# A change to a kernel

A Trainium2 kernel in raw Bass. Each change is traced through the code before it is run; then its result is given, and at the end why.

## The inputs

The reference program's inputs, by name, type and shape:

~~~text
x: float32 [12500, 64]
src: int32 [400000]
dst: int32 [400000]
edge_attr_64: float32 [400000, 64]
L0_gnn_W_lin: float32 [64, 64]
L0_gnn_b_lin: float32 [64]
L0_gnn_W1_agg: float32 [64, 16]
L0_gnn_W1_root: float32 [64, 16]
L0_gnn_b1: float32 [16]
L0_gnn_W2_agg: float32 [16, 64]
L0_gnn_W2_root: float32 [16, 64]
L0_gnn_b2: float32 [64]
L1_gnn_Wn: float32 [64, 64]
L1_gnn_bn: float32 [64]
L1_gnn_We1: float32 [64, 64]
L1_gnn_be1: float32 [64]
L1_gnn_We2: float32 [64, 64]
L1_gnn_be2: float32 [64]
L1_gnn_Wc: float32 [64, 64]
L1_gnn_bc: float32 [64]
L1_gnn_Wp: float32 [64, 64]
L1_gnn_bp: float32 [64]
~~~

## The kernel

This version passes the check below. Parts that the changes do not touch are left out, as marked.

~~~python
import concourse.bass as bass
import concourse.mybir as mybir
# ... lines 3 to 8 stand in the diff
P = 128
V = 12500
E = 400000
F = 64
H = 16
LOG2 = 0.6931471805599453
EPS = 1e-5
SLOTS = 25
EB = P * SLOTS
NB = E // EB
PAIRS = (SLOTS + 1) // 2
HALVES = ((0, 13), (13, SLOTS))
GROUPS = ((0, 4), (4, 7), (7, 10), (10, 13))
NG = len(GROUPS)
WIN = 128
NW = -(-V // WIN)
VP = NW * WIN
SUB = 125
NSUB = 4
# ... lines 28 to 35 stand in the diff
    with ctx:
        def sb(name, shape, dt=F32):
            return ctx.enter_context(nc.sbuf_tensor(name, shape, dt))
        def pb(name, shape):
# ... lines 40 to 49 stand in the diff
        def chunks(t):
            return t.rearrange("(c s q) f -> c q s f", s=NSUB, q=SUB)
# ... lines 52 to 56 left out
        ident = sb("ident", [P, P])
        iota_i = sb("iota_i", [P, P], I32)
        iota_row = sb("iota_row", [P, WIN])
        win_base_i = sb("win_base_i", [P, NW], I32)
# ... lines 61 to 66 stand in the diff
        w1a = sb("w1a", [F, H])
        w1r = sb("w1r", [F, H])
        w2a = sb("w2a", [H, F])
# ... lines 70 to 97 left out
        win_row = sb("win_row", [1, NB])
        visits = sb("visits", [1, 3 * NB], I32)
        src_i = [sb(f"src_i{u}", [P, SLOTS], I32) for u in range(2)]
# ... lines 101 to 110 stand in the diff
        x1 = sb("x1", [SUB, NC * NSUB, F])
        x_n = [sb(f"x_n{b}", [SUB, NSUB, F]) for b in range(2)]
        nT = [sb(f"nT{b}", [F, CH]) for b in range(2)]
        nT2 = [sb(f"nT2_{b}", [F, CH]) for b in range(2)]
# ... lines 115 to 121 stand in the diff
        st_sum = sb("st_sum", [SUB, NSUB])
        st_mean = sb("st_mean", [SUB, NSUB])
        st_var = [sb(f"st_var{b}", [SUB, NSUB]) for b in range(2)]
# ... lines 125 to 137 stand in the diff
        be2_psum = sem("be2_psum")
        setup_done = sem("setup_done")
# ... lines 140 to 146 left out
        a_out = sem("a_out")
# ... lines 148 to 157 left out
        def chunks_of(eng, *stages):
            lags = [lag for _, lag in stages]
            since = 2 * -(-(max(lags) + 2) // 2)
            to = NC - NC % 2
            def step(t, g=None):
                for stage, lag in stages:
                    if g is None and not 0 <= t - lag < NC:
                        continue
                    if g is None:
                        stage(t - lag, (t - lag) // 2, (t - lag) % 2)
                    else:
                        stage(2 * g + (t - lag), g + (t - lag) // 2, (t - lag) % 2)
            for t in range(since):
                step(t)
            with eng.Fori(since // 2, to // 2) as g:
                for b in range(2):
                    step(b, g)
            for t in range(to, NC + max(lags)):
                step(t)
        def later(c):
            return not isinstance(c, int) or c >= 2
        def wait_chunk(eng, signal, c):
            eng.wait_ge(signal, c + 1)
        def wait_freed(eng, signal, c):
            if later(c):
                eng.wait_ge(signal, c - 1)
        def wait_stored(eng, stores, c, g, b):
            if later(c):
                eng.wait_ge(stores[b], 16 * g)
# ... lines 187 to 194 stand in the diff
                for k in range(X_PARTS):
                    sp.dma_start(x1[:, k * X_TILES:(k + 1) * X_TILES, :],
# ... lines 197 to 206 stand in the diff
                pool.memset(ident[:, :], 0.0)
                pool.memset(upto[:, :], 1.0)
                pool.memset(zeros[:, :], 0.0)
                pool.memset(ones_row[:, :], 1.0)
# ... lines 211 to 216 stand in the diff
                pool.affine_select(out=ident[:, :], in_=ident[:, :], compare_op=ALU.not_equal, fill=1.0,
# ... lines 218 to 225 stand in the diff
                        pool.sem_inc(waited, 1)
                    pool.tensor_copy(x_n[b][:, :, :], x1[:, bass.ds(c * NSUB, NSUB), :]).then_inc(a_x_chunk, 1)
# ... lines 228 to 230 left out
            def _(act):
                for tile, dram in loads:
                    act.dma_start(tile, dram).then_inc(weights_in, 16)
                act.wait_ge(iotas, 1)
# ... lines 235 to 237 left out
                def x_turned(c, g, b):
                    wait_chunk(act, a_xT_psum, c)
                    act.copy(nT[b][:, :], bank[b][0:F, 0:CH]).then_inc(a_xT, 1)
                def h0(c, g, b):
                    wait_chunk(act, a_h_psum, c)
                    wait_freed(act, a_p_psum, c)
# ... lines 244 to 249 stand in the diff
                pe.wait_ge(weights_in, ALL_IN)
                def turn_x(c, g, b):
                    wait_chunk(pe, a_x_chunk, c)
                    pe.sem_inc(waited, 1)
                    for s in range(NSUB):
                        last = pe.transpose(bank[b][0:F, s * SUB:(s + 1) * SUB], x_n[b][:, s, :],
                                            ident[0:SUB, 0:SUB])
                    last.then_inc(a_xT_psum, 1)
                def h0(c, g, b):
                    wait_chunk(pe, a_xT, c)
                    pe.sem_inc(waited, 1)
                    pe.matmul(bank[2 + b][0:F, 0:CH], w_lin[:, :], nT[b][:, :], start=True,
                              stop=True).then_inc(a_h_psum, 1)
                def products(c, g, b):
                    wait_chunk(pe, a_h, c)
                    wait_freed(pe, a_out, c)
                    pe.sem_inc(waited, 1)
                    for s in range(NSUB):
                        pe.matmul(bank[4 + b][0:SUB, s * H:(s + 1) * H], nT2[b][:, s * SUB:(s + 1) * SUB],
                                  w1a[:, :], start=True, stop=True)
                    pe.matmul(bank[6 + b][0:H, 0:CH], w1r[:, :], nT2[b][:, :], start=True,
# ... lines 271 to 276 stand in the diff
                last.then_inc(ext_psum, 1)
                pe.wait_ge(ext_sb, 1)
                pe.matmul(bank[5][0:1, 0:NB], win_n[:, :], upto[0:NB, 0:NB], start=True, stop=True)
# ... lines 280 to 285 left out
            @block.vector
            def _(dve):
# ... lines 288 to 293 stand in the diff
                dve.tensor_scalar(n_bc[:, :], c_bc[:, :], -1.0, None, ALU.mult)
                dve.tensor_scalar(bc_off[:, :], c_bc[:, :], -LOG2, None, ALU.add)
                dve.tensor_scalar(be1_off[:, :], c_be1[0:F, :], -LOG2, None, ALU.add)
                dve.drain()
                dve.tensor_scalar(be1_wide[:, :], ones_blk[:, :], be1_off[:, :], None, ALU.mult)
                dve.wait_ge(dst_in, 16)
                dve.tensor_copy(dst_f[:, :, :], dst_f[:, :, :].bitcast(I32))
# ... lines 301 to 312 stand in the diff
                dve.tensor_reduce(ext_t[:, 1:2], bank[4][0:NB, P:2 * P], AX.X, ALU.max)
                dve.drain()
                dve.tensor_copy(ext_i[:, :], ext_t[:, :])
                dve.drain()
                dve.tensor_single_scalar(ext_i[:, :], ext_i[:, :], WIN.bit_length() - 1, ALU.arith_shift_right)
                dve.drain()
                dve.tensor_copy(win_lo[:, :], ext_i[:, 0:1])
                dve.tensor_copy(win_hi[:, :], ext_i[:, 1:2])
                dve.drain()
                dve.scalar_tensor_tensor(win_n[:, :], win_hi[:, :], 1.0, win_lo[:, :], ALU.add,
                                         ALU.subtract).then_inc(ext_sb, 1)
# ... lines 324 to 327 left out
                dve.drain()
# ... lines 329 to 332 left out
        def windows(eng, n, with_first):
            since = eng.value_load(visits[0:1, bass.ds(n, 1)], min_val=0, max_val=NB * NW - 1)
            to = eng.value_load(visits[0:1, bass.ds(n + NB, 1)], min_val=1, max_val=NB * NW)
            if not with_first:
# ... lines 337 to 343 stand in the diff
            hot_made = [sem(f"{tag}_hot_made{h}") for h in range(2)]
# ... lines 345 to 350 stand in the diff
                xT_psum = sem(f"{tag}_xT_psum")
                xT_made = sem(f"{tag}_xT_made")
# ... lines 353 to 363 left out
            def blocks(eng, body):
                with eng.Fori(0, NB // 2) as g:
                    for u in range(2):
                        body(2 * g + u, g, u)
                body(NB - 1, NB // 2, 0)
# ... lines 369 to 380 stand in the diff
                    def body(n, g, u):
# ... lines 382 to 388 stand in the diff
                            ).then_inc(gathered[u], 16)
                    blocks(pool, body)
                @block.tensor
                def _(pe):
                    pe.sem_inc(block_used, 2)
                    if with_edges:
                        pe.sem_inc(e_used, 2)
                    pe.sem_inc(hot_used[0], 1)
                    pe.sem_inc(hot_used[1], 1)
                    def transposes(n, g, u, q):
# ... lines 399 to 401 left out
                        for k in range(a, b):
                            last = pe.transpose(pX[q % 2][:, (k - a) * P:(k - a + 1) * P],
                                                x_e[u][:, k * P:(k + 1) * P], ident[:, :])
                        last.then_inc(xT_psum, 1)
                        if q == NG - 1:
                            pe.wait_ge(xT_psum, NG * n + NG)
                            pe.sem_inc(e_used, 1)
                    def first_layer(n, g, u):
                        transposes(n, g, u, 0)
                        for q in range(NG):
                            if q + 1 < NG:
                                transposes(n, g, u, q + 1)
                            cs, w = cols_of(q)
# ... lines 415 to 418 left out
                    def second_layer(n):
                        for q, (a, b) in enumerate(GROUPS):
                            pe.wait_ge(s1_made, NG * n + q + 1)
                            for k in range(a, b):
                                last = pe.matmul(pZ[q][:, (k - a) * P:(k - a + 1) * P], s1[:, k * P:(k + 1) * P],
                                                 we2_2[:, :], start=True, stop=True)
                            last.then_inc(z2_psum, 1)
                    def add_up(n, g, u):
# ... lines 427 to 433 stand in the diff
                            for h, (a, b) in enumerate(HALVES):
# ... lines 435 to 454 stand in the diff
                    add_up(NB - 1, NB // 2, 0)
                if with_edges:
                    @block.scalar
                    def _(act):
                        act.preload_act_table_set("natural_log_exp_and_others")
                        def log_of(o, in_, bias, made):
# ... lines 461 to 464 left out
                            act.drain()
                            act.activation(o, o, ACT.Exp, scale=-1.0)
                            act.drain()
                            act.activation(o, o, ACT.Ln, bias=1.0).then_inc(made, 1)
                        with act.Fori(0, NB) as n:
                            for q in range(NG):
                                cs, w = cols_of(q)
                                act.wait_ge(xT_psum, NG * n + q + 1)
                                act.copy(xT_e[:, cs], pX[q % 2][:, 0:w]).then_inc(xT_made, 1)
                            for q in range(NG):
                                cs, w = cols_of(q)
                                act.wait_ge(z1_psum, NG * n + q + 1)
                                log_of(lg1[:, cs], pZ[q][:, 0:w], c_be1[:, :], log1_made)
                            for q in range(NG):
                                cs, w = cols_of(q)
                                act.wait_ge(u_made, NG * n + q + NG + 1)
                                log_of(lg2[:, cs], gate_e[:, cs], None, log2_made)
                @block.vector
                def _(dve):
# ... lines 484 to 489 stand in the diff
                            dve.wait_ge(log1_made, NG * n + q + 1)
                            dve.scalar_tensor_tensor(s1[:, cs], pZ[q][:, 0:w], n_be1[:, :], lg1[:, cs],
                                                     ALU.max, ALU.add).then_inc(s1_made, 1)
                        for q in range(NG):
                            cs, w = cols_of(q)
# ... lines 495 to 497 left out
                        for q in range(NG):
                            cs, w = cols_of(q)
                            dve.wait_ge(log2_made, NG * n + q + 1)
                            dve.scalar_tensor_tensor(gate_e[:, cs], gate_e[:, cs], 0.0, lg2[:, cs],
# ... lines 502 to 508 stand in the diff
                            dve.scalar_tensor_tensor(h, gate_e[:, 0:SLOTS * F], -LOG2, h, ALU.add,
                                                     ALU.mult).then_inc(gated, 1)
                        since, to, first = windows(dve, n, True)
                        with dve.Fori(since, to) as visit:
                            window = nc.s_assert_within(
                                visit - since + first, 0, NW - 1,
                                skip_runtime_bounds_check_because="a visit's window is that of a dst")
                            for h, (a, b) in enumerate(HALVES):
# ... lines 517 to 523 stand in the diff
                            dve.wait_ge(hot_used[1], visit + 2)
# ... lines 525 to 539 stand in the diff
        def norm_center(dve, y, var, var_made):
            dve.drain()
            dve.tensor_reduce(st_sum[:, :], y, AX.X, ALU.add)
            dve.drain()
            dve.tensor_scalar(st_mean[:, :], st_sum[:, :], 1.0 / F, None, ALU.mult)
            dve.drain()
            dve.tensor_tensor(y, y, wide(st_mean[:, :]), ALU.subtract)
            dve.drain()
            dve.tensor_tensor(sq[:, :, :], y, y, ALU.mult)
            dve.drain()
            dve.tensor_reduce(st_sum[:, :], sq[:, :, :], AX.X, ALU.add)
            dve.drain()
            dve.tensor_scalar(var, st_sum[:, :], 1.0 / F, EPS, ALU.mult, ALU.add).then_inc(var_made, 1)
        def inverse_root(act, o, var, made):
# ... lines 554 to 561 stand in the diff
        b_store = [sem(f"b_store{b}") for b in range(2)]
        b_deg_out = sem("b_deg_out")
# ... lines 564 to 566 left out
        b_inv_in = sem("b_inv_in")
        with nc.Block() as block:
            @block.vector
            def _(dve):
                dve.wait_ge(b_deg_in, 16)
                dve.tensor_scalar(deg_wide[:, :], deg_wide[:, :], 1.0, None, ALU.max)
                dve.drain()
                dve.reciprocal(deg_wide[:, :], deg_wide[:, :]).then_inc(b_inv, 1)
                dve.wait_ge(b_inv_in, 16)
                def mean_and_root(c, g, b):
                    cs = bass.ds(c * CH, CH)
# ... lines 578 to 586 stand in the diff
                    wait_chunk(dve, b_h_psum, c)
# ... lines 588 to 595 stand in the diff
                def h1(c, g, b):
                    wait_chunk(act, b_pre, c)
                    wait_freed(act, b_out, c)
                    act.activation(nT[b][0:H, :], nT2[b][0:H, :], ACT.Tanh).then_inc(b_h, 1)
                chunks_of(act, (h1, 0))
            @block.tensor
            def _(pe):
                def turn_h1(c, g, b):
                    wait_chunk(pe, b_h, c)
                    wait_freed(pe, b_out, c)
                    pe.sem_inc(waited, 1)
                    for s in range(NSUB):
# ... lines 608 to 623 stand in the diff
                chunks_of(sp, (store_h1, 0))
# ... lines 625 to 636 stand in the diff
        c_var = sem("c_var")
        with nc.Block() as block:
            @block.vector
            def _(dve):
                def mean(c, g, b):
                    cs = bass.ds(c * CH, CH)
# ... lines 643 to 651 stand in the diff
                    dve.tensor_tensor(y, yv[b][:, :, :], y, ALU.add)
                    norm_center(dve, y, x1_var[:, bass.ds(c * NSUB, NSUB)], c_var)
                chunks_of(dve, (mean, 0), (residual, 1))
            @block.gpsimd
            def _(pool):
                def copies(c, g, b):
                    wait_freed(pool, c_o_psum, c)
                    pool.sem_inc(waited, 1)
                    pool.tensor_copy(h_chunk[b][:, :], hT[:, bass.ds(c * CH, CH)]).then_inc(c_root, 1)
                    wait_chunk(pool, c_mean, c)
                    pool.sem_inc(waited, 1)
# ... lines 663 to 665 left out
            def _(act):
                def o_tanh(c, g, b):
                    wait_chunk(act, c_o_psum, c)
                    wait_freed(act, c_var, c)
                    act.activation(yv[b][:, :, :], features(bank[b]), ACT.Tanh).then_inc(c_tanh, 1)
                chunks_of(act, (o_tanh, 0))
            @block.tensor
            def _(pe):
                def products(c, g, b):
                    wait_chunk(pe, c_mean, c)
                    wait_chunk(pe, c_root, c)
                    wait_freed(pe, c_tanh, c)
                    pe.sem_inc(waited, 1)
                    for s in range(NSUB):
                        o = bank[b][0:SUB, s * F:(s + 1) * F]
                        pe.matmul(o, nT2[b][0:H, s * SUB:(s + 1) * SUB], w2a[:, :], start=True, stop=False)
# ... lines 682 to 688 stand in the diff
        f_xT = sem("f_xT")
# ... lines 690 to 692 left out
        with nc.Block() as block:
            @block.scalar
            def _(act):
                inverse_root(act, x1_rstd[:, :], x1_var[:, :], f_rstd)
                def x1_turned(c, g, b):
                    wait_chunk(act, f_xT_psum, c)
                    act.copy(nT[b][:, :], bank[b][0:F, 0:CH]).then_inc(f_xT, 1)
                def out_hn(c, g, b):
                    wait_chunk(act, f_hn_psum, c)
                    wait_stored(act, f_store, c, g, b)
                    act.copy(o_wide[b][:, :, :], features(bank[2 + b])).then_inc(f_out, 1)
                chunks_of(act, (x1_turned, 0), (out_hn, 1))
            @block.vector
            def _(dve):
                dve.wait_ge(f_rstd, 1)
                def divide(c, g, b):
# ... lines 709 to 711 left out
                    if later(c):
                        dve.sem_inc(waited, 1)
# ... lines 714 to 717 left out
            def _(pe):
                def turn_x1(c, g, b):
                    wait_chunk(pe, f_x1, c)
                    wait_freed(pe, f_xT, c)
                    pe.sem_inc(waited, 1)
                    for s in range(NSUB):
                        last = pe.transpose(bank[b][0:F, s * SUB:(s + 1) * SUB], yv[b][:, s, :],
                                            ident[0:SUB, 0:SUB])
                    last.then_inc(f_xT_psum, 1)
                def products(c, g, b):
                    wait_chunk(pe, f_xT, c)
                    wait_freed(pe, f_out, c)
                    pe.sem_inc(waited, 1)
                    for s in range(NSUB):
                        o = bank[2 + b][0:SUB, s * F:(s + 1) * F]
                        pe.matmul(o, nT[b][:, s * SUB:(s + 1) * SUB], wn[:, :], start=True, stop=False)
                        last = pe.matmul(o, ones_row[:, 0:SUB], r_bn[:, :], start=False, stop=True)
                    last.then_inc(f_hn_psum, 1)
                chunks_of(pe, (turn_x1, 0), (products, 1))
            @block.sync
            def _(sp):
                def store_hn(c, g, b):
                    wait_chunk(sp, f_out, c)
                    sp.dma_start(hn_v[c], o_wide[b][:, :, :]).then_inc(f_store[b], 16)
                chunks_of(sp, (store_hn, 0))
                all_stored(sp, f_store)
            @block.gpsimd
# ... lines 745 to 751 stand in the diff
        d_o_psum = sem("d_o_psum")
# ... lines 753 to 757 left out
        with nc.Block() as block:
            @block.tensor
            def _(pe):
# ... lines 761 to 764 left out
                def second(c, g, b):
                    wait_chunk(pe, d_s, c)
                    wait_freed(pe, d_y, c)
                    pe.sem_inc(waited, 1)
                    for s in range(NSUB):
                        o = bank[2 + b][0:SUB, s * F:(s + 1) * F]
                        pe.matmul(o, nT[b][:, s * SUB:(s + 1) * SUB], wp[:, :], start=True, stop=False)
                        last = pe.matmul(o, ones_row[:, 0:SUB], r_bp[:, :], start=False, stop=True)
                    last.then_inc(d_o_psum, 1)
# ... lines 774 to 845 left out
~~~

## The check

Each version is built for the chip and then run in the instruction-level simulator with its race detector on. The run must end, and the outputs must be finite and agree with the reference within bounds. A version can fail by a data race, a semaphore race, a deadlock, NaN or inf, wrong values, a read of memory that it has not written, or a refusal by the build. The simulator fills memory that was never written with NaN and refuses most reads of bytes that still belong to an earlier tile.

## Change 1, to the kernel above

~~~diff
--- before.py
+++ after.py
@@ -3,6 +3,7 @@
 from contextlib import ExitStack
 F32 = mybir.dt.float32
 I32 = mybir.dt.int32
+BF16 = mybir.dt.bfloat16
 ALU = mybir.AluOpType
 ACT = mybir.ActivationFunctionType
 AX = mybir.AxisListType
@@ -28,8 +29,13 @@
 CH = SUB * NSUB
 NC = V // CH
 assert NB * EB == E and NC * CH == V
-MSG0 = 48
-ONES_AT = 32
+ROW0 = 4 * H
+HI, MID, ONES, LO = 0, H, 2 * H, 3 * H
+SEL = 4
+AUP = 25
+NA = 4 * AUP
+BIG = 2.0 ** 126
+assert NA >= NW and AUP * H <= 512
 def gnn_kernel(nc, x, src, dst, edge, W_lin, b_lin, W1_agg, W1_root, b1, W2_agg, W2_root, b2,
                WnT, bn, We1T, be1, We2T, be2, WcT, bc, WpT, bp, out):
     ctx = ExitStack()
@@ -40,10 +46,11 @@
             return ctx.enter_context(nc.psum_tensor(name, shape, F32))
         def sem(name):
             return ctx.enter_context(nc.semaphore(name))
-        p1_table = nc.dram_tensor("p1_table", (V, H), F32).ap()
-        h1_table = nc.dram_tensor("h1_table", (V, H), F32).ap()
+        p1_table = nc.dram_tensor("p1_table", (V, ROW0), BF16).ap()
+        h1_table = nc.dram_tensor("h1_table", (V, ROW0), BF16).ap()
         hn_table = nc.dram_tensor("hn_table", (V, F), F32).ap()
         deg_dram = nc.dram_tensor("deg_dram", (2, VP), F32).ap()
+        sel_dram = nc.dram_tensor("sel_dram", (NB, 2 * SEL * P), BF16).ap()
         src_v = src.rearrange("(n p j) -> n p j", p=P, j=SLOTS)
         dst_v = dst.rearrange("(n p j) -> p n j", p=P, j=SLOTS)
         edge_v = edge.rearrange("(n p j) f -> n p (j f)", p=P, j=SLOTS)
@@ -61,6 +68,7 @@
         win_base = sb("win_base", [P, NW])
         upto = sb("upto", [P, P])
         zeros = sb("zeros", [F, CH])
+        add_parts = sb("add_parts", [ROW0, P])
         ones_row = sb("ones_row", [1, P])
         ones_blk = sb("ones_blk", [F, P])
         w_lin = sb("w_lin", [F, F])
@@ -101,10 +109,23 @@
         hot = [sb(f"hot{h}", [P, b - a, WIN]) for h, (a, b) in enumerate(HALVES)]
         big = sb("big", [P, 2, SLOTS * F])
         rows = [big[:, u, :].rearrange("p (j f) -> p j f", f=F) for u in range(2)]
-        msgs = [big[:, u, 0:SLOTS * MSG0].rearrange("p (j f) -> p j f", f=MSG0) for u in range(2)]
+        msgs = [big[:, u, :].bitcast(BF16)[:, 0:SLOTS * ROW0].rearrange("p (j f) -> p j f", f=ROW0)
+                for u in range(2)]
+        hot0 = [hot[h][:, :, :].rearrange("p j w -> p (j w)").bitcast(BF16)[:, 0:(b - a) * WIN]
+                .rearrange("p (j w) -> p j w", w=WIN) for h, (a, b) in enumerate(HALVES)]
+        node_col = sb("node_col", [P, 1])
+        node_col_i = sb("node_col_i", [P, 1], I32)
+        others = sb("others", [NA, NA, H], BF16)
+        table0 = sb("table0", [P, NA, ROW0], BF16)
+        sel_in = [sb(f"sel_in{u}", [P, 2, SEL * P], BF16) for u in range(2)]
+        sel_hot = sb("sel_hot", [P, 2, SEL * P], BF16)
+        part_max = sb("part_max", [P, SEL, 2, H])
+        rest = sb("rest", [P, SEL, H])
+        picked = sb("picked", [P, SEL, H])
         acc = sb("acc", [F, VP])
         shared = sb("shared", [P, V])
         hT = shared[0:H, :]
+        inv_rows = shared[2 * H:3 * H, :]
         XE = (SLOTS + 1) * F
         x_e = [shared[:, u * XE:(u + 1) * XE] for u in range(2)]
         xT_e, lg1, s1, gate_e, lg2 = (shared[:, k * XE:(k + 1) * XE] for k in range(2, 7))
@@ -115,7 +136,8 @@
         h_chunk = [sb(f"h_chunk{b}", [H, CH]) for b in range(2)]
         inv_deg = sb("inv_deg", [H, CH])
         deg_wide = sb("deg_wide", [P, NW])
-        o_small = [sb(f"o_small{b}", [SUB, NSUB, H]) for b in range(2)]
+        o_small = [sb(f"o_small{b}", [SUB, NSUB, ROW0], BF16) for b in range(2)]
+        o_rest = sb("o_rest", [SUB, NSUB, H])
         o_wide = [sb(f"o_wide{b}", [SUB, NSUB, F]) for b in range(2)]
         yv = [sb(f"yv{b}", [SUB, NSUB, F]) for b in range(2)]
         sq = sb("sq", [SUB, NSUB, F])
@@ -125,13 +147,19 @@
         st_rstd = [sb(f"st_rstd{b}", [SUB, NSUB]) for b in range(2)]
         x1_var = sb("x1_var", [SUB, NC * NSUB])
         x1_rstd = sb("x1_rstd", [SUB, NC * NSUB])
-        bank = [pb(f"bank{i}", [P, 512]) for i in range(8)]
+        banks = pb("banks", [P, 8 * 512])
+        bank = [banks[:, i * 512:(i + 1) * 512] for i in range(8)]
         waited = sem("waited")
         weights_in = sem("weights_in")
         dst_in = sem("dst_in")
         iotas = sem("iotas")
         consts = sem("consts")
         small = sem("small")
+        sel_src_in = sem("sel_src_in")
+        sel_digits = sem("sel_digits")
+        sel_turned = sem("sel_turned")
+        sel_rows = sem("sel_rows")
+        sel_out = sem("sel_out")
         ext_psum = sem("ext_psum")
         ext_sb = sem("ext_sb")
         visit_psum = sem("visit_psum")
@@ -187,8 +215,24 @@
         def all_stored(eng, stores):
             eng.wait_ge(stores[0], 16 * (NC - NC // 2))
             eng.wait_ge(stores[1], 16 * (NC // 2))
+        def table_rows(dve, o, ps, made):
+            v = ps[0:SUB, 0:NSUB * H].rearrange("q (s f) -> q s f", f=H)
+            dve.tensor_copy(o[:, :, HI:HI + H], v)
+            dve.drain()
+            dve.tensor_tensor(o_rest[:, :, :], v, o[:, :, HI:HI + H], ALU.subtract)
+            dve.drain()
+            dve.tensor_copy(o[:, :, MID:MID + H], o_rest[:, :, :])
+            dve.drain()
+            dve.tensor_tensor(o[:, :, LO:LO + H], o_rest[:, :, :], o[:, :, MID:MID + H],
+                              ALU.subtract).then_inc(made, 1)
         def features(ps):
             return ps[0:SUB, 0:NSUB * F].rearrange("q (s f) -> q s f", f=F)
+        SB = SEL * NB
+        sel_src = big[:, 0, 0:SB].bitcast(I32).rearrange("p (n j) -> p n j", j=SEL)
+        sel_digit_i = big[:, 0, SB:2 * SB].bitcast(I32)
+        sel_digit = [big[:, 1, d * SB:(d + 1) * SB].rearrange("p (j n) -> p j n", n=NB) for d in range(2)]
+        sel_row = hot[0][:, :, :].rearrange("p j w -> p (j w)").bitcast(BF16)[0:NB, 0:2 * SEL * P]
+        assert 2 * SB <= SLOTS * F
         with nc.Block() as block:
             @block.sync
             def _(sp):
@@ -197,10 +241,15 @@
                                  x_all[:, k * X_TILES:(k + 1) * X_TILES, :]).then_inc(a_x_in, 16)
                     if k == 0:
                         sp.dma_start(dst_f[:, :, :].bitcast(I32), dst_v).then_inc(dst_in, 16)
+                        sp.dma_start(sel_src, src.rearrange("(n p j) -> p n j", p=P, j=SLOTS)
+                                     [:, :, SLOTS - SEL:]).then_inc(sel_src_in, 16)
                 def store_p1(c, g, b):
                     wait_chunk(sp, a_out, c)
                     sp.dma_start(p1_v[c], o_small[b][:, :, :]).then_inc(a_store[b], 16)
                 chunks_of(sp, (store_p1, 0))
+                sp.wait_ge(sel_rows, 1)
+                sp.dma_start(sel_dram, sel_row).then_inc(sel_out, 16)
+                sp.wait_ge(sel_out, 16)
                 all_stored(sp, a_store)
             @block.gpsimd
             def _(pool):
@@ -211,6 +260,7 @@
                 pool.memset(ones_blk[:, :], 1.0)
                 pool.memset(we1_2[:, :], 0.0)
                 pool.memset(we2_2[:, :], 0.0)
+                pool.iota(node_col_i[:, :], pattern=[[0, 1]], base=0, channel_multiplier=1)
                 pool.iota(iota_i[:, :], pattern=[[1, WIN]], base=0, channel_multiplier=0)
                 pool.iota(win_base_i[:, :], pattern=[[WIN, NW]], base=0, channel_multiplier=0).then_inc(iotas, 1)
                 pool.wait_ge(iotas, 1)
@@ -218,8 +268,21 @@
                                    base=0, pattern=[[-1, P]], channel_multiplier=1)
                 pool.affine_select(out=upto[:, :], in_=upto[:, :], compare_op=ALU.is_ge, fill=0.0,
                                    base=0, pattern=[[1, P]], channel_multiplier=-1)
+                pool.memset(add_parts[:, :], 0.0)
                 pool.memset(acc[:, :], 0.0)
-                pool.memset(big[:, :, :], 1.0).then_inc(consts, 1)
+                pool.memset(others[:, :, :], -BIG)
+                pool.memset(table0[:, :, :], 0.0)
+                for b in range(2):
+                    pool.memset(o_small[b][:, :, ONES:LO], 1.0)
+                pool.drain().then_inc(iotas, 1)
+                pool.wait_ge(iotas, 2)
+                for part in (HI, MID, LO):
+                    pool.affine_select(out=add_parts[:, 0:H], in_=add_parts[:, 0:H], compare_op=ALU.not_equal,
+                                       fill=1.0, base=-part, pattern=[[-1, H]], channel_multiplier=1)
+                    pool.drain()
+                pool.affine_select(out=others[:, :, :], in_=others[:, :, :], compare_op=ALU.not_equal,
+                                   fill=0.0, base=0, pattern=[[-1, NA], [0, H]],
+                                   channel_multiplier=1).then_inc(consts, 1)
                 def x_chunk(c, g, b):
                     wait_freed(pool, a_xT_psum, c)
                     if later(c):
@@ -244,6 +307,10 @@
                     act.activation(nT2[b][:, :], bank[2 + b][0:F, 0:CH], ACT.Identity,
                                    bias=c_lin[:, :]).then_inc(a_h, 1)
                 chunks_of(act, (x_turned, 0), (h0, 1))
+                act.wait_ge(sel_turned, 1)
+                for k in range(0, 2 * SEL, 4):
+                    last = act.copy(sel_row[:, k * P:(k + 4) * P], bank[k // 4][0:NB, :])
+                last.then_inc(sel_rows, 1)
             @block.tensor
             def _(pe):
                 pe.wait_ge(consts, 1)
@@ -271,6 +338,12 @@
                               stop=True).then_inc(a_p_psum, 1)
                 chunks_of(pe, (turn_x, 0), (h0, 1), (products, 2))
                 pe.wait_ge(a_out, NC)
+                pe.wait_ge(sel_digits, 1)
+                for k in range(2 * SEL):
+                    last = pe.transpose(bank[k // 4][0:NB, (k % 4) * P:(k % 4 + 1) * P],
+                                        sel_digit[k // SEL][:, k % SEL, :], ident[:, :])
+                last.then_inc(sel_turned, 1)
+                pe.wait_ge(a_out, NC)
                 pe.wait_ge(small, 1)
                 for k in range(2):
                     last = pe.transpose(bank[4][0:NB, k * P:(k + 1) * P], dst_ext[:, k, :], ident[:, :])
@@ -288,6 +361,7 @@
                 dve.wait_ge(iotas, 1)
                 dve.tensor_copy(iota_row[:, :], iota_i[:, :])
                 dve.tensor_copy(win_base[:, :], win_base_i[:, :])
+                dve.tensor_copy(node_col[:, :], node_col_i[:, :])
                 dve.wait_ge(weights_in, ALL_IN)
                 dve.wait_ge(consts, 1)
                 dve.tensor_scalar(n_be1[:, :], c_be1[:, :], -1.0, None, ALU.mult)
@@ -301,12 +375,19 @@
                 dve.drain()
                 dve.tensor_reduce(dst_ext[:, 0, :], dst_f[:, :, :], AX.X, ALU.min)
                 dve.tensor_reduce(dst_ext[:, 1, :], dst_f[:, :, :], AX.X, ALU.max).then_inc(small, 1)
+                dve.wait_ge(sel_src_in, 16)
+                for d, (op, by) in enumerate(((ALU.bitwise_and, P - 1),
+                                              (ALU.arith_shift_right, P.bit_length() - 1))):
+                    dve.tensor_single_scalar(sel_digit_i, sel_src.rearrange("p n j -> p (n j)"), by, op)
+                    dve.drain()
+                    last = dve.tensor_copy(sel_digit[d], sel_digit_i.rearrange("p (n j) -> p j n", j=SEL))
+                    dve.drain()
+                dve.sem_inc(sel_digits, 1)
                 def out_p1(c, g, b):
                     wait_chunk(dve, a_p_psum, c)
                     wait_stored(dve, a_store, c, g, b)
                     dve.tensor_scalar(hT[:, bass.ds(c * CH, CH)], bank[6 + b][0:H, 0:CH], c_b1[:, :], None, ALU.add)
-                    dve.tensor_copy(o_small[b][:, :, :],
-                                    bank[4 + b][0:SUB, 0:NSUB * H].rearrange("q (s f) -> q s f", f=H)).then_inc(a_out, 1)
+                    table_rows(dve, o_small[b], bank[4 + b], a_out)
                 chunks_of(dve, (out_p1, 0))
                 dve.wait_ge(ext_psum, 1)
                 dve.tensor_reduce(ext_t[:, 0:1], bank[4][0:NB, 0:P], AX.X, ALU.min)
@@ -337,7 +418,7 @@
                 return since, to, None
             first = eng.value_load(visits[0:1, bass.ds(n + 2 * NB, 1)], min_val=0, max_val=NW - 1)
             return since, to, first
-        def edge_phase(tag, table, buf, width, cols, with_edges):
+        def edge_phase(tag, table, buf, hots, width, cols, with_edges):
             idx_in = [sem(f"{tag}_idx_in{u}") for u in range(2)]
             gathered = [sem(f"{tag}_gathered{u}") for u in range(2)]
             block_used = sem(f"{tag}_block_used")
@@ -345,6 +426,15 @@
             hot_used = [sem(f"{tag}_hot_used{h}") for h in range(2)]
             acc_added = sem(f"{tag}_acc_added")
             sums = bank[7]
+            took = SLOTS if with_edges else SLOTS - SEL
+            if not with_edges:
+                table_in = sem(f"{tag}_table_in")
+                sel_read = [sem(f"{tag}_sel_read{u}") for u in range(2)]
+                sel_made = sem(f"{tag}_sel_made")
+                sel_psum = sem(f"{tag}_sel_psum")
+                sel_taken = sem(f"{tag}_sel_taken")
+                msgs_made = sem(f"{tag}_msgs_made")
+                NP = 3
             if with_edges:
                 e_in = [sem(f"{tag}_e_in{u}") for u in range(2)]
                 e_used = sem(f"{tag}_e_used")
@@ -369,12 +459,22 @@
             with nc.Block() as block:
                 @block.sync
                 def _(sp):
+                    if not with_edges:
+                        whole = V // P
+                        sp.dma_start(table0[:, 0:whole, :],
+                                     table[0:whole * P, :].rearrange("(a p) c -> p a c", p=P)).then_inc(table_in, 16)
+                        sp.dma_start(table0[0:V - whole * P, whole, :],
+                                     table[whole * P:V, :]).then_inc(table_in, 16)
                     def body(n, g, u):
                         if with_edges:
                             sp.wait_ge(e_used, n + 1)
                             sp.dma_start(x_e[u][:, 0:SLOTS * F], edge_v[n]).then_inc(e_in[u], 16)
                         sp.wait_ge(block_used, n + 1)
                         sp.dma_start(src_i[u][:, :], src_v[n]).then_inc(idx_in[u], 16)
+                        if not with_edges:
+                            sp.dma_start(sel_in[u][:, :, :].rearrange("p d e -> p (d e)"),
+                                         sel_dram[bass.ds(n, 1), :].to_broadcast([P, 2 * SEL * P])
+                                         ).then_inc(sel_read[u], 16)
                     blocks(sp, body)
                 @block.gpsimd
                 def _(pool):
@@ -382,7 +482,7 @@
                         pool.wait_ge(block_used, n + 1)
                         pool.wait_ge(idx_in[u], 16 * (g + 1))
                         pool.sem_inc(waited, 1)
-                        for j in range(SLOTS):
+                        for j in range(took):
                             pool.indirect_dma_start(
                                 buf[u][:, j, 0:width], None, table,
                                 bass.IndirectOffsetOnAxis(ap=src_i[u][:, j:j + 1], axis=0),
@@ -427,7 +527,8 @@
                         if with_edges:
                             pe.wait_ge(gated, n + 1)
                         else:
-                            pe.wait_ge(gathered[u], 16 * SLOTS * (g + 1))
+                            pe.wait_ge(gathered[u], 16 * took * (g + 1))
+                            pe.wait_ge(msgs_made, n + 1)
                         since, to, _ = windows(pe, n, False)
                         with pe.Fori(since, to) as visit:
                             pe.wait_ge(acc_added, visit + 1)
@@ -435,20 +536,40 @@
                                 pe.wait_ge(hot_made[h], visit + 1)
                                 for j in range(a, b):
                                     last = pe.matmul(sums[0:cols, 0:WIN], buf[u][:, j, 0:cols],
-                                                     hot[h][:, j - a, :], start=(j == 0), stop=(j == SLOTS - 1))
+                                                     hots[h][:, j - a, :], start=(j == 0), stop=(j == SLOTS - 1))
                                 last.then_inc(hot_used[h], 1)
                         pe.drain().then_inc(block_used, 1)
+                    def pick(n):
+                        pe.wait_ge(sel_made, n + 1)
+                        for k in range(SEL):
+                            e = slice(k * P, (k + 1) * P)
+                            for half in range(2):
+                                t = 2 * k + half
+                                pe.wait_ge(sel_taken, 2 * SEL * n + t + 1)
+                                for i in range(2):
+                                    o = bank[2 * ((t + 0) % 2) + i][:, 0:AUP * H]
+                                    aa = slice((2 * half + i) * AUP, (2 * half + i + 1) * AUP)
+                                    for m, part in enumerate((HI, MID, LO)):
+                                        pe.matmul(o, sel_hot[:, 0, e], table0[:, aa, part:part + H],
+                                                  start=(m == 0), stop=False)
+                                    last = pe.matmul(o, sel_hot[0:NA, 1, e], others[:, aa, :], start=False,
+                                                     stop=True)
+                                last.then_inc(sel_psum, 1)
                     def body(n, g, u):
-                        if with_edges:
+                        if not with_edges:
+                            pick(n + 1)
+                            add_up(n, g, u)
+                        else:
                             ahead = (n + 1, g + u, 1 - u)
                             first_layer(*ahead)
                             add_up(n, g, u)
                             second_layer(ahead[0])
-                        else:
-                            add_up(n, g, u)
                     if with_edges:
                         first_layer(0, 0, 0)
                         second_layer(0)
+                    else:
+                        pe.wait_ge(table_in, 32)
+                        pick(0)
                     with pe.Fori(0, NB // 2) as g:
                         for u in range(2):
                             body(2 * g + u, g, u)
@@ -484,6 +605,34 @@
                     dve.sem_inc(acc_added, 1)
                     if with_edges:
                         dve.sem_inc(u_made, NG)
+                    def digit_hots(n, g, u):
+                        dve.wait_ge(sel_read[u], 16 * (g + 1))
+                        for d in range(2):
+                            last = dve.tensor_scalar(sel_hot[:, d, :], sel_in[u][:, d, :], node_col[:, :], None,
+                                                     ALU.is_equal)
+                        last.then_inc(sel_made, 1)
+                    def pick(n, u):
+                        for k in range(SEL):
+                            for half in range(2):
+                                t = 2 * k + half
+                                dve.wait_ge(sel_psum, 2 * SEL * n + t + 1)
+                                pair = banks[:, (t % 2) * 1024:(t % 2 + 1) * 1024].rearrange(
+                                    "p (i c) -> p i c", i=2)[:, :, 0:AUP * H].rearrange(
+                                    "p i (a f) -> p f i a", f=H)
+                                dve.tensor_reduce(part_max[:, k, half, :], pair, AX.XY,
+                                                  ALU.max).then_inc(sel_taken, 1)
+                        dve.drain()
+                        dve.tensor_tensor(picked[:, :, :], part_max[:, :, 0, :], part_max[:, :, 1, :], ALU.max)
+                        dve.drain()
+                        o = msgs[u][:, SLOTS - SEL:, :]
+                        dve.tensor_copy(o[:, :, HI:HI + H], picked[:, :, :])
+                        dve.drain()
+                        dve.tensor_tensor(rest[:, :, :], picked[:, :, :], o[:, :, HI:HI + H], ALU.subtract)
+                        dve.drain()
+                        dve.tensor_copy(o[:, :, MID:MID + H], rest[:, :, :])
+                        dve.drain()
+                        dve.tensor_tensor(o[:, :, LO:LO + H], rest[:, :, :], o[:, :, MID:MID + H],
+                                          ALU.subtract).then_inc(msgs_made, 1)
                     def edge_network(n):
                         for q in range(NG):
                             cs, w = cols_of(q)
@@ -502,7 +651,7 @@
                                                      ALU.max, ALU.add)
                     def add_up(n, g, u):
                         if with_edges:
-                            dve.wait_ge(gathered[u], 16 * SLOTS * (g + 1))
+                            dve.wait_ge(gathered[u], 16 * took * (g + 1))
                             dve.sem_inc(waited, 1)
                             dve.drain()
                             h = big[:, u, :]
@@ -517,7 +666,7 @@
                                 dve.wait_ge(hot_used[h], visit + 1)
                                 d = dst_f[:, bass.ds(n, 1), a:b].rearrange("p o j -> p (o j)")
                                 dve.scalar_tensor_tensor(
-                                    hot[h][:, :, :], d.unsqueeze(2).to_broadcast([P, b - a, WIN]),
+                                    hots[h], d.unsqueeze(2).to_broadcast([P, b - a, WIN]),
                                     win_base[:, bass.ds(window, 1)],
                                     iota_row[:, :].unsqueeze(1).to_broadcast([P, b - a, WIN]),
                                     ALU.subtract, ALU.is_equal).then_inc(hot_made[h], 1)
@@ -525,15 +674,29 @@
                             dve.wait_ge(acc_added, visit + 1)
                             a_w = acc[0:cols, bass.ds(window * WIN, WIN)]
                             dve.tensor_tensor(a_w, a_w, sums[0:cols, 0:WIN], ALU.add).then_inc(acc_added, 1)
-                    def body(n, g, u):
-                        add_up(n, g, u)
+                    def body(n, g, u, last=False):
                         if with_edges:
+                            add_up(n, g, u)
                             edge_network(n + 1)
+                        else:
+                            pick(n + 1, 1 - u)
+                            if not last:
+                                digit_hots(n + 2, g + 1, u)
+                            add_up(n, g, u)
                     if with_edges:
                         edge_network(0)
-                    with dve.Fori(0, NB // 2) as g:
+                    else:
+                        for u in range(2):
+                            dve.memset(msgs[u][:, SLOTS - SEL:, ONES:LO], 1.0)
+                        dve.sem_inc(sel_taken, 2)
+                        digit_hots(0, 0, 0)
+                        pick(0, 0)
+                        digit_hots(1, 0, 1)
+                    with dve.Fori(0, NB // 2 - 1) as g:
                         for u in range(2):
                             body(2 * g + u, g, u)
+                    body(NB - 3, NB // 2 - 1, 0)
+                    body(NB - 2, NB // 2 - 1, 1, last=True)
                     add_up(NB - 1, NB // 2, 0)
         def wide(per_row):
             return per_row.unsqueeze(2).to_broadcast([SUB, NSUB, F])
@@ -554,8 +717,9 @@
             act.activation(o, var, ACT.Ln)
             act.drain()
             act.activation(o, o, ACT.Exp, scale=-0.5).then_inc(made, 1)
-        edge_phase("e1", p1_table, msgs, H, MSG0, False)
+        edge_phase("e1", p1_table, msgs, hot0, ROW0, ROW0, False)
         b_pre = sem("b_pre")
+        b_sum_psum = sem("b_sum_psum")
         b_h = sem("b_h")
         b_h_psum = sem("b_h_psum")
         b_out = sem("b_out")
@@ -578,9 +742,10 @@
                     wait_freed(dve, b_h, c)
                     dve.sem_inc(waited, 1)
                     dve.drain()
-                    dve.tensor_copy(inv_deg[:, :], acc[ONES_AT:ONES_AT + H, cs])
+                    dve.tensor_copy(inv_deg[:, :], inv_rows[:, cs])
                     dve.drain()
-                    dve.tensor_tensor(nT2[b][0:H, :], acc[0:H, cs], inv_deg[:, :], ALU.mult)
+                    wait_chunk(dve, b_sum_psum, c)
+                    dve.tensor_tensor(nT2[b][0:H, :], bank[2 + b][0:H, 0:CH], inv_deg[:, :], ALU.mult)
                     dve.drain()
                     dve.tensor_tensor(nT2[b][0:H, :], nT2[b][0:H, :], hT[:, cs], ALU.add).then_inc(b_pre, 1)
                 def out_h1(c, g, b):
@@ -588,8 +753,7 @@
                     wait_stored(dve, b_store, c, g, b)
                     dve.sem_inc(waited, 1)
                     dve.tensor_copy(hT[:, bass.ds(c * CH, CH)], nT[b][0:H, :])
-                    dve.tensor_copy(o_small[b][:, :, :],
-                                    bank[b][0:SUB, 0:NSUB * H].rearrange("q (s f) -> q s f", f=H)).then_inc(b_out, 1)
+                    table_rows(dve, o_small[b], bank[b], b_out)
                 chunks_of(dve, (mean_and_root, 0), (out_h1, 2))
             @block.scalar
             def _(act):
@@ -608,16 +772,20 @@
                         last = pe.transpose(bank[b][0:SUB, s * H:(s + 1) * H], nT[b][0:H, s * SUB:(s + 1) * SUB],
                                             ident[0:H, 0:H])
                     last.then_inc(b_h_psum, 1)
-                chunks_of(pe, (turn_h1, 0))
+                def add_rows(c, g, b):
+                    wait_freed(pe, b_pre, c)
+                    pe.matmul(bank[2 + b][:, 0:CH], add_parts[:, :], acc[:, bass.ds(c * CH, CH)], start=True,
+                              stop=True).then_inc(b_sum_psum, 1)
+                chunks_of(pe, (add_rows, 0), (turn_h1, 1))
             @block.sync
             def _(sp):
-                sp.dma_start(deg_dram[0:1, :], acc[ONES_AT:ONES_AT + 1, :]).then_inc(b_deg_out, 16)
+                sp.dma_start(deg_dram[0:1, :], acc[ONES:ONES + 1, :]).then_inc(b_deg_out, 16)
                 sp.wait_ge(b_deg_out, 16)
                 sp.dma_start(deg_wide[:, :], deg_dram[0, :].rearrange("(p w) -> p w", p=P)).then_inc(b_deg_in, 16)
                 sp.wait_ge(b_inv, 1)
                 sp.dma_start(deg_dram[1, :].rearrange("(p w) -> p w", p=P), deg_wide[:, :]).then_inc(b_inv_out, 16)
                 sp.wait_ge(b_inv_out, 16)
-                sp.dma_start(acc[ONES_AT:ONES_AT + H, :], deg_dram[1:2, :].to_broadcast([H, VP])).then_inc(b_inv_in, 16)
+                sp.dma_start(inv_rows, deg_dram[1:2, 0:V].to_broadcast([H, V])).then_inc(b_inv_in, 16)
                 def store_h1(c, g, b):
                     wait_chunk(sp, b_out, c)
                     sp.dma_start(h1_v[c], o_small[b][:, :, :]).then_inc(b_store[b], 16)
@@ -625,12 +793,14 @@
                 all_stored(sp, b_store)
             @block.gpsimd
             def _(pool):
+                pool.wait_ge(b_deg_out, 16)
                 with pool.Fori(0, NC) as c:
                     wait_chunk(pool, b_pre, c)
                     pool.sem_inc(waited, 1)
-                    pool.tensor_copy(acc[0:H, bass.ds(c * CH, CH)], zeros[0:H, :])
-        edge_phase("e2", h1_table, msgs, H, H, False)
+                    pool.tensor_copy(acc[:, bass.ds(c * CH, CH)], zeros[:, :])
+        edge_phase("e2", h1_table, msgs, hot0, ROW0, ROW0, False)
         c_mean = sem("c_mean")
+        c_sum_psum = sem("c_sum_psum")
         c_root = sem("c_root")
         c_o_psum = sem("c_o_psum")
         c_tanh = sem("c_tanh")
@@ -643,9 +813,11 @@
                     wait_freed(dve, c_o_psum, c)
                     dve.sem_inc(waited, 1)
                     dve.drain()
-                    dve.tensor_copy(inv_deg[:, :], acc[ONES_AT:ONES_AT + H, cs])
+                    dve.tensor_copy(inv_deg[:, :], inv_rows[:, cs])
                     dve.drain()
-                    dve.tensor_tensor(nT2[b][0:H, :], acc[0:H, cs], inv_deg[:, :], ALU.mult).then_inc(c_mean, 1)
+                    wait_chunk(dve, c_sum_psum, c)
+                    dve.tensor_tensor(nT2[b][0:H, :], bank[2 + b][0:H, 0:CH], inv_deg[:, :],
+                                      ALU.mult).then_inc(c_mean, 1)
                 def residual(c, g, b):
                     wait_chunk(dve, c_tanh, c)
                     y = x1[:, bass.ds(c * NSUB, NSUB), :]
@@ -682,7 +854,11 @@
                         pe.matmul(o, h_chunk[b][:, s * SUB:(s + 1) * SUB], w2r[:, :], start=False, stop=False)
                         last = pe.matmul(o, ones_row[:, 0:SUB], r_b2[:, :], start=False, stop=True)
                     last.then_inc(c_o_psum, 1)
-                chunks_of(pe, (products, 0))
+                def add_rows(c, g, b):
+                    wait_freed(pe, c_mean, c)
+                    pe.matmul(bank[2 + b][:, 0:CH], add_parts[:, :], acc[:, bass.ds(c * CH, CH)], start=True,
+                              stop=True).then_inc(c_sum_psum, 1)
+                chunks_of(pe, (add_rows, 0), (products, 1))
         f_rstd = sem("f_rstd")
         f_x1 = sem("f_x1")
         f_xT_psum = sem("f_xT_psum")
@@ -745,7 +921,7 @@
             def _(pool):
                 for u in range(2):
                     pool.memset(x_e[u][:, SLOTS * F:], 0.0)
-        edge_phase("e3", hn_table, rows, F, F, True)
+        edge_phase("e3", hn_table, rows, [h[:, :, :] for h in hot], F, F, True)
         d_c_psum = sem("d_c_psum")
         d_log = sem("d_log")
         d_s = sem("d_s")
~~~

### Trace

1. Hunks in order.
   - Constants: ROW0=64, parts HI 0, MID 16, ONES 32, LO 48; SEL=4, AUP=25, NA=100.
   - Tables p1 and h1 become bf16 of 64 columns. `sel_dram` is new, 125 x 1024 bf16.
   - SBUF: add_parts, node_col, others, table0, sel_in, sel_hot, part_max, rest, picked, o_rest. Views hot0, msgs and inv_rows. o_small is wider.
   - PSUM: one tensor `banks`, sliced into eight.
   - Setup block: SP loads the last four src slots, DVE makes digits, PE turns them, ACT copies them to sel_row, SP stores them. Pool builds add_parts and others. `table_rows` splits fp32 into three bf16 parts.
   - Edge phase: SP loads table0 and sel_in; Pool gathers 21 slots; PE and DVE gain `pick`; DVE gains `digit_hots`. Semaphores table_in, sel_read, sel_made, sel_psum, sel_taken, msgs_made.
   - Phases b and c: add_rows on PE into bank 2+b, reciprocal degrees in inv_rows, acc cleared on 64 rows.

2. Does the setup path give the right digits? `sel_src` is [p, 125, 4]. The mask 127 and the shift by 7 give p and a, with a at most 97. Transposes k=0..7 put [125, 128] into banks 0 and 1 at (k%4)*128. ACT copies 512 columns twice, so a row is (d, j, p), which matches `sel_in[u]` as [P, 2, 512]. Values up to 127 are exact in bf16.

3. `dve.drain()` followed by `dve.sem_inc(sel_digits, 1)` puts the increment on a separate instruction. The PSUM page of the Trainium skill says that an increment on a trailing nop is no completion signal, but also that a drain waits for the engine to go fully idle, and here a drain stands before the increment. PE also executes `pe.wait_ge(a_out, NC)` first, and a_out rises on DVE instructions issued later, behind further drains. That wait covers the read as well, and it also frees banks 0 and 1.

4. Pool constants: `base=-part`, multiplier 1 and pattern -1 put 1.0 at add_parts[part+j, j]. The drains separate the in-place passes. others is 0 where partition equals a and -2^126 elsewhere, exact in bf16. table0 is zeroed before the loads; its loads cover 97 whole groups plus 84 rows, which is 12500. o_small's ONES columns are set before consts, and DVE waits for consts. These bytes are all written before use.

5. Is the picked value right? The hi, mid and lo products select row p in each a; others adds 0 only at the edge's a. The maximum over 25 a in each of two banks, then over two halves, returns the value. The 400 fp32 columns fit one bank. The reduce view [p, f, i, a] with XY matches banks 2*(t%2) and its successor. The numbers hold.

6. Space. Large tensors: x1 25600, acc 50176, shared 50000, big 12800, hot 12800, dst_f 12500 (its accesses name 125 x 25), in all 163876 bytes. The smaller printed ones give about 31660. Growth is add_parts 512, node_col 8, others 3200, table0 12800, sel_in 4096, sel_hot 2048, part_max 512, rest and picked 512, o_small 512, o_rest 256, that is 24456. The printed sum is near 219990, plus left-out weights of a few KB. That is below 224 KiB (229376) but above the 208 KiB (212992) that the SBUF page gives once descriptor scratch is reserved. How `nc` is set up with respect to that scratch is not printed, so a refusal stays a real second candidate.

7. PE and DVE handshake in `pick`. DVE starts with `dve.sem_inc(sel_taken, 2)`. PE at t=0 needs 1, at t=1 needs 2, and at t=2 needs 3, the first reduce. DVE needs sel_psum 8n+t+1. Both sides advance. sel_hot is rewritten by digit_hots(n+2) only after DVE's pick(n+1) has seen all eight sel_psum counts of that block, so PE has finished reading.

8. Is sel_in loaded in time for `digit_hots`, which now runs two blocks ahead? SP's body reads:
   `sp.wait_ge(block_used, n + 1)`, then the src_i load, then the sel_in load with `then_inc(sel_read[u], 16)`.
   PE begins with `pe.sem_inc(block_used, 2)`, and each add_up ends with `pe.drain().then_inc(block_used, 1)`.
   - n=0 needs 1, satisfied; sel_read[0]=16.
   - n=1 needs 2, satisfied; sel_read[1]=16.
   - n=2 needs 3, so PE must finish add_up(0).

9. DVE by hand in e1. Before the loop: digit_hots(0,0,0) needs sel_read[0]>=16; pick(0,0); digit_hots(1,0,1) needs sel_read[1]>=16. All are met. First loop trip, body(0,0,0): `pick(n + 1, 1 - u)` is pick(1,1). PE serves it from pick(1), with sel_made=2 met. Then `digit_hots(n + 2, g + 1, u)` is digit_hots(2,1,0), whose first line `dve.wait_ge(sel_read[u], 16 * (g + 1))` asks sel_read[0]>=32. Only then does DVE reach add_up(0,0,0).

10. PE after pick(1) enters add_up(0). gathered[0] and msgs_made>=1 are met, and `windows` gives at least one visit for a block of real destinations. In the first visit PE executes `pe.wait_ge(hot_made[h], visit + 1)`. hot_made rises only from DVE's `scalar_tensor_tensor(hots[h], ...)` in its own add_up(0).

11. Could another increment break the ring? block_used has its initial 2 and PE's one per add_up. sel_read[0] gets 16 from block 0 and the next 16 from block 2's load, which SP holds behind block_used>=3. The ring is:
   - DVE waits for sel_read[0]=32;
   - SP waits for block_used=3;
   - PE waits for hot_made[0]=1;
   - that comes from DVE's add_up(0), behind DVE's wait.

   Pool cannot help: its block 2 also waits for block_used. No timing changes this, since each stream is in program order. The same distance would repeat at every middle trip, and `last=True` only skips the final one.

12. Remaining places. add_rows in phases b and c writes bank 2+b, freed by b_pre or c_mean two chunks back. Pool clears acc after b_pre, which follows b_sum_psum, and after b_deg_out for the degree row. inv_rows lies on partitions 32-47, apart from hT on 0-15, and survives e2, since x_e is used only later. No fault appears there.

13. Weighing. The ring in steps 8 to 11 stops the first edge phase on every schedule, with sel_read[0] at 16, block_used at 2 and hot_made[0] at 0. The space sum could stop the build earlier, but only if the scratch is taken from these tensors, which the printed code does not settle. The forecast is a deadlock in e1's first loop trip, with a refusal for space as the runner-up.

Verdict before the run: it deadlocks (chance of passing: 3 in 100).

### Result

The version was refused by the build.

~~~text
AssertionError: ran out of SBUF while allocating tensor nT2_1 (dt.float32[64, 500]); need 2000B, have 688B (base=228656, top=229344)
  line 1019, in kernel: gnn_kernel(nc, *args)
  line 135, in gnn_kernel: nT2 = [sb(f"nT2_{b}", [F, CH]) for b in range(2)]
  line 44, in sb: return ctx.enter_context(nc.sbuf_tensor(name, shape, dt))
~~~

## Trying a fix

Allocation stops at `nT2_1`: top 229344 less base 228656 leaves 688 bytes for its 2000. With the 13688 printed after it, 15688 are due, so the overrun is 15000 before padding. The change's new tensors add 24456 bytes, of which `table0`, `others`, `sel_in` and `sel_hot` take 22144. They are used with `shared`, where only `hT` and `inv_rows` are then live, and partitions 64 to 127 beside `acc` are idle. The repair moves those two rows there and lays the four tensors over `shared`. `hT` then starts in another quadrant than `nT2[b]`, so the add reads a copy in `h_chunk[b]`. The refusal also hid the ring of trace steps 8 to 11: the `sel_in` load must precede the `block_used` wait, gated by `sel_made` two blocks back.

~~~diff
--- before.py
+++ after.py
@@ -116,15 +116,18 @@
         node_col = sb("node_col", [P, 1])
         node_col_i = sb("node_col_i", [P, 1], I32)
-        others = sb("others", [NA, NA, H], BF16)
-        table0 = sb("table0", [P, NA, ROW0], BF16)
-        sel_in = [sb(f"sel_in{u}", [P, 2, SEL * P], BF16) for u in range(2)]
-        sel_hot = sb("sel_hot", [P, 2, SEL * P], BF16)
         part_max = sb("part_max", [P, SEL, 2, H])
         rest = sb("rest", [P, SEL, H])
         picked = sb("picked", [P, SEL, H])
-        acc = sb("acc", [F, VP])
+        acc_all = sb("acc", [P, VP])
+        acc = acc_all[0:F, :]
+        hT = acc_all[F:F + H, 0:V]
+        inv_rows = acc_all[F + 2 * H:F + 3 * H, 0:V]
         shared = sb("shared", [P, V])
-        hT = shared[0:H, :]
-        inv_rows = shared[2 * H:3 * H, :]
+        halfs = shared[:, :].bitcast(BF16)
+        T0, T1, SW = NA * ROW0, NA * ROW0 + NA * H, 2 * SEL * P
+        table0 = halfs[:, 0:T0].rearrange("p (a c) -> p a c", c=ROW0)
+        others = halfs[0:NA, T0:T1].rearrange("p (a f) -> p a f", f=H)
+        sel_in = [halfs[:, T1 + u * SW:T1 + (u + 1) * SW].rearrange("p (d e) -> p d e", d=2) for u in range(2)]
+        sel_hot = halfs[:, T1 + 2 * SW:T1 + 3 * SW].rearrange("p (d e) -> p d e", d=2)
         XE = (SLOTS + 1) * F
         x_e = [shared[:, u * XE:(u + 1) * XE] for u in range(2)]
@@ -470,10 +473,11 @@
                             sp.wait_ge(e_used, n + 1)
                             sp.dma_start(x_e[u][:, 0:SLOTS * F], edge_v[n]).then_inc(e_in[u], 16)
-                        sp.wait_ge(block_used, n + 1)
-                        sp.dma_start(src_i[u][:, :], src_v[n]).then_inc(idx_in[u], 16)
                         if not with_edges:
+                            sp.wait_ge(sel_made, n + 1)
                             sp.dma_start(sel_in[u][:, :, :].rearrange("p d e -> p (d e)"),
                                          sel_dram[bass.ds(n, 1), :].to_broadcast([P, 2 * SEL * P])
                                          ).then_inc(sel_read[u], 16)
+                        sp.wait_ge(block_used, n + 1)
+                        sp.dma_start(src_i[u][:, :], src_v[n]).then_inc(idx_in[u], 16)
                     blocks(sp, body)
                 @block.gpsimd
@@ -541,5 +545,5 @@
                         pe.drain().then_inc(block_used, 1)
                     def pick(n):
-                        pe.wait_ge(sel_made, n + 1)
+                        pe.wait_ge(sel_made, n + 3)
                         for k in range(SEL):
                             e = slice(k * P, (k + 1) * P)
@@ -690,4 +694,5 @@
                             dve.memset(msgs[u][:, SLOTS - SEL:, ONES:LO], 1.0)
                         dve.sem_inc(sel_taken, 2)
+                        dve.sem_inc(sel_made, 2)
                         digit_hots(0, 0, 0)
                         pick(0, 0)
@@ -744,9 +749,10 @@
                     dve.drain()
                     dve.tensor_copy(inv_deg[:, :], inv_rows[:, cs])
+                    dve.tensor_copy(h_chunk[b][:, :], hT[:, cs])
                     dve.drain()
                     wait_chunk(dve, b_sum_psum, c)
                     dve.tensor_tensor(nT2[b][0:H, :], bank[2 + b][0:H, 0:CH], inv_deg[:, :], ALU.mult)
                     dve.drain()
-                    dve.tensor_tensor(nT2[b][0:H, :], nT2[b][0:H, :], hT[:, cs], ALU.add).then_inc(b_pre, 1)
+                    dve.tensor_tensor(nT2[b][0:H, :], nT2[b][0:H, :], h_chunk[b][:, :], ALU.add).then_inc(b_pre, 1)
                 def out_h1(c, g, b):
                     wait_chunk(dve, b_h_psum, c)
~~~

The overlay returns 22144 bytes against 15000 missing, about 7000 to spare for padding. The four views end at column 5536 of the 12500 in `shared`, and all are dead before e3. `sel_made` starts at 2, so block n+2's digits load once `digit_hots(n)` is done, and the ring opens. New risks are the Pool copy from partition 64, accesses to `acc` and `hT` told apart only by partition, and left-out lines that use `acc` as a tensor. A pass is more likely than not. Chance of passing: 69 in 100.

The patched version passed the check.

The run confirms that the patched version fits and ends in the simulator; it was not run on a chip. It cures the shortage and keeps the whole change, at the price of one more DVE copy per chunk of phase b. The `sel_made` hunks were not run alone, so the ring is not proven. "must precede the `block_used` wait" is too strong: `digit_hots(n + 2, g + 1, u)` after `add_up(n, g, u)` also opens it.

## Why change 1 failed

SBUF holds every tensor of the kernel at once, whatever phase uses it, so their sum decides. Without the growth the allocation would end at 219888 before padding, below the top of 229344, so these lines fitted before the change.

The printed tensors before `nT2_1`, with `dst_f` sized from its accesses, come to 204308, so 24348 bytes of base belong to none of these. The 16 KiB DMA-descriptor scratch that the Trainium skill's SBUF page subtracts is likely among them.

On a chip. The build refuses this version, so no program exists and nothing reaches a chip.

The trace in hindsight. Step 6 went wrong. It summed the printed tensors to "near 219990" (a recount gives 219996), named 212992 as what the SBUF page leaves after scratch, and then treated the scratch as open. The printed sum, with `dst_f` sized from its accesses, exceeds that budget by about 7,000 bytes before any other left-out tensor. By the page's figure the refusal was the forecast. Step 13 then ranked a hang above it, although a refused build comes before any run.

The ring of steps 8 to 11 holds on the printed lines, though it was not run. The patched version does not have it: block 2's `sel_in` load there needs `sel_made` at 3, which the seed of 2 and `digit_hots(0, 0, 0)` supply.

To carry over. When a change adds or widens SBUF tensors, compare the byte sum per partition with the SBUF page's usable 208 KiB rather than the 224 KiB active. If the printed tensors alone exceed it, rank the build's refusal above any fault that needs a run.
